# Mixture-of-experts FFN: packing only tokens that spike into expert tiles, with tiles beyond the first eight run under a runtime condition

A Trainium2 kernel in Tile, reviewed for correctness before it was run.

## The reference

~~~python
import numpy as np
import jax
import jax.numpy as jnp
def _softmax(x, axis=-1):
    return jax.nn.softmax(x, axis=axis)
def _gelu(x):
    return jax.nn.gelu(x, approximate=True)
def _silu(x):
    return jax.nn.silu(x)
def _sigmoid(x):
    return jax.nn.sigmoid(x)
def _layernorm(x, axis=-1, eps=1e-05):
    m = jnp.mean(x, axis=axis, keepdims=True)
    v = jnp.var(x, axis=axis, keepdims=True)
    return (x - m) / jnp.sqrt(v + eps)
def _scatter_add(tgt, idx, src, axis=0):
    return tgt.at[idx].add(src)
def _segment_sum(src, seg, n):
    return jax.ops.segment_sum(src, seg, n)
kernel_name = 'mk_adaln_ffn_d1_seqx_r4_637a3e'
def setup_inputs(seed: int=0):
    np.random.seed(seed)
    _w = jnp.asarray
    def _rec_inputs():
        import jax
        import jax.numpy as jnp
        _rk = jax.random.key(seed)
        x = -0.000125 + 0.9999 * jax.random.normal(jax.random.fold_in(_rk, 1), (32, 64, 256), jnp.float32)
        _lenS = 64 - jax.random.randint(jax.random.fold_in(_rk, 7), (32,), 0, max(1, 64 // 4) + 1, jnp.int32)
        _lenS2 = 64 - jax.random.randint(jax.random.fold_in(_rk, 8), (32,), 0, max(1, 64 // 4) + 1, jnp.int32)
        cond_1024 = jax.random.uniform(jax.random.fold_in(_rk, 11), (32, 256), jnp.float32, 0.0, 0.999927)
        return (x, cond_1024)
    x, cond_1024 = _rec_inputs()
    def _L0_cond_setup():
        import jax, jax.numpy as jnp
        import numpy as np
        DT = 0.001
        key = jax.random.key(seed)
        k1, k2 = jax.random.split(key)
        inputs = jax.random.normal(k1, (16, 512, 256), dtype=jnp.float32)
        initial_state = jax.random.uniform(k2, (16, 256), dtype=jnp.float32)
        return {'inputs': inputs, 'initial_state': initial_state}
    _L0_cond_all = _L0_cond_setup()
    _L0_cond_in = {k: v for k, v in _L0_cond_all.items() if k in ()}
    del _L0_cond_all
    def _L0_ffn_setup():
        import jax, jax.numpy as jnp
        import numpy as np
        HID, FFN, E, K = (256, 1024, 8, 2)
        CAP_FACTOR = 1.25
        key = jax.random.key(seed)
        k1, k2, k3, k4 = jax.random.split(key, 4)
        B, T = (4, 512)
        x = jax.random.normal(k1, (B, T, HID), dtype=jnp.float32)
        router_w = jax.random.normal(k2, (E, HID), dtype=jnp.float32) * 0.02
        w1 = jax.random.normal(k3, (E, HID, FFN), dtype=jnp.float32) * 0.02
        w2 = jax.random.normal(k4, (E, FFN, HID), dtype=jnp.float32) * 0.02
        return {'x': x, 'router_w': router_w, 'w1': w1, 'w2': w2}
    _L0_ffn_all = _L0_ffn_setup()
    _L0_ffn_in = {k: v for k, v in _L0_ffn_all.items() if k in ('router_w', 'w1', 'w2')}
    del _L0_ffn_all
    return {'x': x, 'cond_1024': cond_1024, 'L0_ffn_router_w': _L0_ffn_in['router_w'], 'L0_ffn_w1': _L0_ffn_in['w1'], 'L0_ffn_w2': _L0_ffn_in['w2']}
def reference(x, cond_1024, L0_ffn_router_w, L0_ffn_w1, L0_ffn_w2):
    import jax
    import jax.numpy as jnp
    def _L0_cond_ref(inputs, initial_state):
        import jax, jax.numpy as jnp
        import numpy as np
        DT = 0.001
        rates = jax.nn.relu(inputs) * DT
        c = initial_state[:, None, :] + jnp.cumsum(rates, axis=1)
        fl = jnp.floor(c)
        prev = jnp.concatenate([jnp.floor(initial_state)[:, None, :], fl[:, :-1, :]], axis=1)
        spikes = fl - prev
        return spikes / DT
    def _L0_ffn_ref(x, router_w, w1, w2):
        import jax, jax.numpy as jnp
        import numpy as np
        HID, FFN, E, K = (256, 1024, 8, 2)
        CAP_FACTOR = 1.25
        B, T, H = x.shape
        N = B * T
        x_flat = x.reshape(N, H)
        C = max(1, int(CAP_FACTOR * N / E * K))
        logits = x_flat @ router_w.T
        probs = jax.nn.softmax(logits, axis=-1)
        top_v, top_i = jax.lax.top_k(probs, K)
        top_v = top_v / jnp.sum(top_v, axis=-1, keepdims=True)
        out = jnp.zeros_like(x_flat)
        for k in range(K):
            eid = top_i[:, k]
            gate = top_v[:, k]
            onehot = jax.nn.one_hot(eid, E, dtype=jnp.int32)
            pos = jnp.take_along_axis(jnp.cumsum(onehot, axis=0), eid[:, None], axis=1)[:, 0] - 1
            keep = pos < C
            slot = jnp.where(keep, eid * C + pos, E * C)
            buf = jnp.zeros((E * C + 1, H), dtype=x.dtype).at[slot].add(x_flat * keep[:, None].astype(x.dtype))
            expert_in = buf[:E * C].reshape(E, C, H)
            h = jax.nn.gelu(jnp.einsum('ech,ehf->ecf', expert_in, w1), approximate=False)
            y = jnp.einsum('ecf,efh->ech', h, w2)
            tok = y.reshape(E * C, H)[jnp.minimum(slot, E * C - 1)]
            out = out + tok * (gate * keep.astype(x.dtype))[:, None]
        return out.reshape(B, T, H)
    x = x + _L0_ffn_ref(_L0_cond_ref(x, cond_1024), L0_ffn_router_w, L0_ffn_w1, L0_ffn_w2)
    return x
_drawn_inputs = setup_inputs
def setup_inputs(seed=0):
    import zlib
    import numpy as np
    out = dict(_drawn_inputs(seed))
    spreads = {}
    factors = {}
    for name, (base, spread) in spreads.items():
        noise = np.random.default_rng([zlib.crc32(name.encode()), seed]).standard_normal(out[name].shape)
        drawn = base * np.exp(spread * noise) if base else spread * noise
        out[name] = jnp.asarray(drawn.astype(out[name].dtype))
    for name, factor in factors.items():
        out[name] = (out[name] * factor).astype(out[name].dtype)
    return out
~~~

## The kernel before

This version passed the check below.

~~~python
from contextlib import ExitStack
import concourse.bass as bass
import concourse.tile as tile
from concourse import mybir
from concourse._compat import with_exitstack
from concourse.masks import make_identity, make_upper_triangular
F32 = mybir.dt.float32
I32 = mybir.dt.int32
U32 = mybir.dt.uint32
AF = mybir.ActivationFunctionType
ALU = mybir.AluOpType
AX = mybir.AxisListType
PSUM = bass.MemoryType.PSUM
DT = 0.001
INV_DT = 999.99995
TINY = 2.0**-126
CAP_FACTOR = 1.25
@with_exitstack
def adaln_ffn_kernel(
    ctx: ExitStack,
    tc: tile.TileContext,
    x: bass.AP,
    cond: bass.AP,
    router_w: bass.AP,
    w1: bass.AP,
    w2: bass.AP,
    out: bass.AP,
):
    nc = tc.nc
    P = 128
    B, T, H = x.shape
    E, _, FF = w1.shape
    K = 2
    N = B * T
    NB = N // P
    HC = H // P
    FC = FF // P
    WE = HC * FF
    assert WE == FC * H
    CAP = max(1, int(CAP_FACTOR * N / E * K))
    NT = (K * N + E * (P - 1)) // P
    MAXT = -(-min(K * CAP, N) // P)
    GB = 4
    NG = NB // GB
    BG = GB * P // T
    xf = x.rearrange("b t h -> (b t) h").rearrange("(i p) h -> p i h", p=P)
    of = out.rearrange("b t h -> (b t) h").rearrange("(i p) h -> p i h", p=P)
    const = ctx.enter_context(tc.tile_pool(name="const", bufs=1))
    wpool = ctx.enter_context(tc.tile_pool(name="weights", bufs=1))
    dram = ctx.enter_context(tc.tile_pool(name="dram", bufs=1, space=bass.MemoryType.DRAM))
    x_sb = const.tile([P, NB, H], F32, name="x_sb")
    for g in range(NG):
        nc.sync.dma_start(x_sb[:, g * GB : (g + 1) * GB, :], xf[:, g * GB : (g + 1) * GB, :])
    cond_sb = const.tile([B, H], F32, name="cond_sb")
    nc.scalar.dma_start(cond_sb, cond)
    rw_sb = const.tile([E, H], F32, name="rw_sb")
    nc.scalar.dma_start(rw_sb, router_w)
    w1_sb = wpool.tile([P, E * WE], F32, name="w1_sb")
    w2_sb = wpool.tile([P, E * WE], F32, name="w2_sb")
    for e in range(E):
        nc.sync.dma_start(
            w1_sb[:, e * WE : (e + 1) * WE].rearrange("p (c f) -> p c f", c=HC),
            w1[e].rearrange("(c p) f -> p c f", p=P),
        )
        nc.sync.dma_start(
            w2_sb[:, e * WE : (e + 1) * WE].rearrange("p (c h) -> p c h", c=FC),
            w2[e].rearrange("(c p) h -> p c h", p=P),
        )
    spk_dram = dram.tile([N, H], F32, name="spk_dram")
    y_dram = dram.tile([NT * P, H], F32, name="y_dram")
    ident = const.tile([P, P], F32, name="ident")
    make_identity(nc, ident)
    tri = const.tile([P, P], F32, name="tri")
    make_upper_triangular(nc, tri)
    trib = const.tile([P, P], F32, name="trib")
    make_upper_triangular(nc, trib)
    for j in range(P // T - 1):
        nc.gpsimd.memset(trib[j * T : (j + 1) * T, (j + 1) * T :], 0.0)
    ones = const.tile([P, P], F32, name="ones")
    nc.gpsimd.memset(ones, 1.0)
    def iota_f(name, shape, pattern, base=0, channel_multiplier=0):
        t_i = const.tile(shape, I32, name=name + "_i")
        nc.gpsimd.iota(t_i, pattern=pattern, base=base, channel_multiplier=channel_multiplier)
        t_f = const.tile(shape, F32, name=name)
        nc.vector.tensor_copy(t_f, t_i)
        return t_f
    iota_p = iota_f("iota_p", [P, P], [[1, P]])
    iota_t = iota_f("iota_t", [P, NT], [[1, NT]])
    iota_x = iota_f("iota_x", [P, MAXT], [[P, MAXT]])
    tok_id = iota_f("tok_id", [P, NB], [[P, NB]], channel_multiplier=1)
    rev_e = iota_f("rev_e", [P, E], [[-1, E]], base=E)
    slot_u = const.tile([P, K, NB], U32, name="slot_u")
    gate = const.tile([P, K, NB], F32, name="gate")
    idx_u = const.tile([P, NT], U32, name="idx_u")
    off_i = const.tile([P, NT], I32, name="off_i")
    with ExitStack() as s1:
        big = s1.enter_context(tc.tile_pool(name="big", bufs=1))
        work = s1.enter_context(tc.tile_pool(name="work", bufs=2))
        ps_c = s1.enter_context(tc.tile_pool(name="ps_c", bufs=2, space=PSUM))
        ps_t = s1.enter_context(tc.tile_pool(name="ps_t", bufs=2, space=PSUM))
        ps_1 = s1.enter_context(tc.tile_pool(name="ps_1", bufs=1, space=PSUM))
        initT = big.tile([P, HC, B], F32, name="initT")
        rwT = big.tile([P, HC, E], F32, name="rwT")
        for c in range(HC):
            tp = ps_t.tile([P, 512], F32, tag="tp", name=f"tpi{c}")
            nc.tensor.transpose(tp[:, :B], cond_sb[:, c * P : (c + 1) * P], ident[:B, :B])
            nc.vector.tensor_copy(initT[:, c, :], tp[:, :B])
            tp = ps_t.tile([P, 512], F32, tag="tp", name=f"tpr{c}")
            nc.tensor.transpose(tp[:, :E], rw_sb[:, c * P : (c + 1) * P], ident[:E, :E])
            nc.vector.tensor_copy(rwT[:, c, :], tp[:, :E])
        lg_ps = ps_1.tile([P, NB, E], F32, name="lg_ps")
        for g in range(NG):
            rates = work.tile([P, GB, H], F32, name="rates")
            nc.vector.tensor_scalar(
                rates, x_sb[:, g * GB : (g + 1) * GB, :], 0.0, DT, ALU.max, ALU.mult
            )
            spk = work.tile([P, HC, GB * P], F32, name="spk")
            for c in range(HC):
                cs = ps_c.tile([P, BG, T], F32, name="cs")
                csf = cs.rearrange("p b t -> p (b t)")
                for i in range(GB):
                    nc.tensor.matmul(
                        csf[:, i * P : (i + 1) * P],
                        rates[:, i, c * P : (c + 1) * P],
                        trib,
                        start=True,
                        stop=True,
                    )
                ini = initT[:, c, g * BG : (g + 1) * BG].unsqueeze(2)
                acc = work.tile([P, BG, T + 1], F32, name="acc")
                nc.vector.tensor_copy(acc[:, :, 0:1], ini)
                nc.vector.tensor_tensor(acc[:, :, 1:], cs, ini.to_broadcast([P, BG, T]), ALU.add)
                rnd = work.tile([P, BG, T + 1], I32, name="rnd")
                nc.vector.tensor_copy(rnd, acc)
                above = work.tile([P, BG, T + 1], F32, name="above")
                nc.vector.tensor_tensor(above, rnd, acc, ALU.is_gt)
                fl = acc
                nc.vector.tensor_tensor(fl, rnd, above, ALU.subtract)
                nc.vector.tensor_tensor(
                    spk[:, c, :].rearrange("p (b t) -> p b t", t=T),
                    fl[:, :, 1:],
                    fl[:, :, :T],
                    ALU.subtract,
                )
                nc.scalar.mul(spk[:, c, :], spk[:, c, :], INV_DT)
            spt = work.tile([P, GB, H], F32, name="spt")
            for i in range(GB):
                for c in range(HC):
                    nc.tensor.matmul(
                        lg_ps[:, g * GB + i, :],
                        spk[:, c, i * P : (i + 1) * P],
                        rwT[:, c, :],
                        start=(c == 0),
                        stop=(c == HC - 1),
                    )
                tp = ps_t.tile([P, 512], F32, tag="tp", name=f"tps{g}_{i}")
                for c in range(HC):
                    nc.tensor.transpose(
                        tp[:, c * P : (c + 1) * P], spk[:, c, i * P : (i + 1) * P], ident
                    )
                nc.scalar.copy(spt[:, i, :], tp[:, :H])
            nc.scalar.dma_start(
                spk_dram[g * GB * P : (g + 1) * GB * P, :].rearrange("(i p) h -> p i h", p=P), spt
            )
        def bc(ap, n):
            return ap.unsqueeze(2).to_broadcast([P, ap.shape[1], n])
        pr = big.tile([P, NB, E], F32, name="pr")
        red = big.tile([P, NB], F32, name="red")
        nc.vector.tensor_reduce(red, lg_ps, AX.X, ALU.max)
        nc.vector.tensor_tensor(pr, lg_ps, bc(red, E), ALU.subtract)
        nc.scalar.activation(pr, pr, AF.Exp)
        nc.vector.tensor_reduce(red, pr, AX.X, ALU.add)
        nc.vector.reciprocal(red, red)
        nc.vector.tensor_tensor(pr, pr, bc(red, E), ALU.mult)
        prf = pr.rearrange("p b e -> p (b e)")
        nc.vector.scalar_tensor_tensor(prf, prf, TINY, prf, ALU.is_ge, ALU.mult)
        oh = big.tile([P, K, NB, E], F32, name="oh")
        top = big.tile([P, K, NB], F32, name="top")
        tmp = big.tile([P, NB, E], F32, name="tmp")
        rev_bc = rev_e.unsqueeze(1).to_broadcast([P, NB, E])
        for k in range(K):
            nc.vector.tensor_reduce(top[:, k, :], pr, AX.X, ALU.max)
            nc.vector.tensor_tensor(tmp, pr, bc(top[:, k, :], E), ALU.is_equal)
            nc.vector.tensor_tensor(tmp, tmp, rev_bc, ALU.mult)
            nc.vector.tensor_reduce(red, tmp, AX.X, ALU.max)
            nc.vector.tensor_tensor(oh[:, k], tmp, bc(red, E), ALU.is_equal)
            if k < K - 1:
                ohf = oh[:, k].rearrange("p b e -> p (b e)")
                nc.vector.scalar_tensor_tensor(prf, ohf, -2.0, prf, ALU.mult, ALU.add)
        nc.vector.tensor_tensor(red, top[:, 0, :], top[:, 1, :], ALU.add)
        nc.vector.reciprocal(red, red)
        nc.vector.tensor_tensor(top, top, red.unsqueeze(1).to_broadcast([P, K, NB]), ALU.mult)
        ohf = oh.rearrange("p k b e -> p (k b e)")
        cum_ps = ps_1.tile([P, K * NB * E], F32, name="cum_ps")
        nc.tensor.matmul(cum_ps, tri, ohf, start=True, stop=True)
        tot_ps = ps_1.tile([P, K, NB, E], F32, name="tot_ps")
        nc.tensor.matmul(
            tot_ps.rearrange("p k b e -> p (k b e)"), ones, ohf, start=True, stop=True
        )
        tot = big.tile([P, K, NB, E], F32, name="tot")
        nc.vector.tensor_copy(tot, tot_ps)
        sums = tot
        d = 1
        while d < NB:
            nxt = big.tile([P, K, NB, E], F32, name=f"sums{d}")
            for k in range(K):
                nc.vector.tensor_copy(nxt[:, k, :d], sums[:, k, :d])
                nc.vector.tensor_tensor(nxt[:, k, d:], sums[:, k, d:], sums[:, k, : NB - d], ALU.add)
            sums, d = nxt, 2 * d
        pos = big.tile([P, K, NB, E], F32, name="pos")
        posf = pos.rearrange("p k b e -> p (k b e)")
        nc.vector.tensor_tensor(posf, sums.rearrange("p k b e -> p (k b e)"), tot.rearrange("p k b e -> p (k b e)"), ALU.subtract)
        nc.vector.tensor_tensor(posf, cum_ps, posf, ALU.add)
        nc.vector.tensor_tensor(posf, posf, ohf, ALU.mult)
        place = big.tile([P, K * NB], F32, name="place")
        nc.vector.tensor_reduce(place, pos.rearrange("p k b e -> p (k b) e"), AX.X, ALU.add)
        keep = big.tile([P, K * NB], F32, name="keep")
        nc.vector.tensor_scalar(keep, place, float(CAP), None, ALU.is_le)
        nc.vector.tensor_tensor(
            gate.rearrange("p k b -> p (k b)"), top.rearrange("p k b -> p (k b)"), keep, ALU.mult
        )
        kept = big.tile([P, K, E], F32, name="kept")
        nc.vector.tensor_scalar(kept, sums[:, :, NB - 1, :], float(CAP), None, ALU.min)
        rows = big.tile([P, E], F32, name="rows")
        nc.vector.tensor_tensor(rows, kept[:, 0, :], kept[:, 1, :], ALU.add)
        over = big.tile([P, E, MAXT], F32, name="over")
        nc.vector.tensor_tensor(
            over, bc(rows, MAXT), iota_x.unsqueeze(1).to_broadcast([P, E, MAXT]), ALU.is_gt
        )
        ntile = big.tile([P, E], F32, name="ntile")
        nc.vector.tensor_reduce(ntile, over, AX.X, ALU.add)
        ends = ntile
        d = 1
        while d < E:
            nxt = big.tile([P, E], F32, name=f"ends{d}")
            nc.vector.tensor_copy(nxt[:, :d], ends[:, :d])
            nc.vector.tensor_tensor(nxt[:, d:], ends[:, d:], ends[:, : E - d], ALU.add)
            ends, d = nxt, 2 * d
        base = big.tile([P, K, E], F32, name="base")
        nc.vector.tensor_tensor(base[:, 0, :], ends, ntile, ALU.subtract)
        nc.vector.tensor_scalar(base[:, 0, :], base[:, 0, :], float(P), None, ALU.mult)
        nc.vector.tensor_tensor(base[:, 1, :], base[:, 0, :], kept[:, 0, :], ALU.add)
        past = big.tile([P, NT, E], F32, name="past")
        nc.vector.tensor_tensor(
            past, ends.unsqueeze(1).to_broadcast([P, NT, E]), bc(iota_t, E), ALU.is_le
        )
        texp = big.tile([P, NT], F32, name="texp")
        nc.vector.tensor_reduce(texp, past, AX.X, ALU.add)
        nc.vector.tensor_scalar(off_i, texp, float(E - 1), float(WE), ALU.min, ALU.mult)
        for k in range(K):
            nc.vector.tensor_tensor(
                pos[:, k], oh[:, k], base[:, k, :].unsqueeze(1).to_broadcast([P, NB, E]), ALU.mult
            )
        slot = big.tile([P, K * NB], F32, name="slot")
        nc.vector.tensor_reduce(slot, pos.rearrange("p k b e -> p (k b) e"), AX.X, ALU.add)
        nc.vector.scalar_tensor_tensor(slot, slot, -1.0, place, ALU.add, ALU.add)
        nc.vector.tensor_tensor(slot, slot, keep, ALU.mult)
        slot_f = slot_u.rearrange("p k b -> p (k b)")
        nc.vector.tensor_copy(slot_f, slot)
        part_i = big.tile([P, K * NB], I32, name="part_i")
        nc.vector.tensor_scalar(part_i, slot_f.bitcast(I32), P - 1, None, ALU.bitwise_and)
        part = big.tile([P, K * NB], F32, name="part")
        nc.vector.tensor_copy(part, part_i)
        tl = big.tile([P, K * NB], F32, name="tl")
        nc.vector.tensor_tensor(tl, slot, part, ALU.subtract)
        nc.vector.tensor_scalar(tl, tl, 1.0 / P, 1.0, ALU.mult, ALU.add)
        nc.vector.tensor_tensor(tl, tl, keep, ALU.mult)
        nc.vector.tensor_scalar(tl, tl, -1.0, None, ALU.add)
        hit = big.tile([P, K * NB, NT], F32, name="hit")
        nc.vector.tensor_tensor(
            hit, iota_t.unsqueeze(1).to_broadcast([P, K * NB, NT]), bc(tl, NT), ALU.is_equal
        )
        idx_ps = ps_1.tile([P, NT], F32, name="idx_ps")
        for j in range(K * NB):
            i = j % NB
            sel = work.tile([P, P], F32, name="sel")
            nc.vector.tensor_scalar(
                sel, iota_p, part[:, j : j + 1], tok_id[:, i : i + 1], ALU.is_equal, ALU.mult
            )
            nc.tensor.matmul(
                idx_ps, sel, hit[:, j, :], start=(j == 0), stop=(j == K * NB - 1)
            )
        nc.vector.tensor_copy(idx_u, idx_ps)
    with ExitStack() as s2:
        xp = s2.enter_context(tc.tile_pool(name="xp", bufs=4))
        hp = s2.enter_context(tc.tile_pool(name="hp", bufs=2))
        yp = s2.enter_context(tc.tile_pool(name="yp", bufs=3))
        ps_x = s2.enter_context(tc.tile_pool(name="ps_x", bufs=1, space=PSUM))
        ps_h = s2.enter_context(tc.tile_pool(name="ps_h", bufs=3, space=PSUM))
        ps_ht = s2.enter_context(tc.tile_pool(name="ps_ht", bufs=2, space=PSUM))
        ps_y = s2.enter_context(tc.tile_pool(name="ps_y", bufs=2, space=PSUM))
        def first(t):
            xg = xp.tile([P, H], F32, name="xg")
            nc.gpsimd.indirect_dma_start(
                out=xg,
                out_offset=None,
                in_=spk_dram[:, :],
                in_offset=bass.IndirectOffsetOnAxis(ap=idx_u[:, t : t + 1], axis=0),
            )
            off = nc.values_load(
                off_i[0:1, t : t + 1],
                engines=[mybir.EngineType.PE],
                min_val=0,
                max_val=(E - 1) * WE,
                skip_runtime_bounds_check_because="the expert's index is clamped to E - 1",
            )
            xt_ps = ps_x.tile([P, HC, P], F32, name="xt_ps")
            for c in range(HC):
                nc.tensor.transpose(xt_ps[:, c, :], xg[:, c * P : (c + 1) * P], ident)
            xt = xp.tile([P, HC, P], F32, name="xt")
            nc.vector.tensor_copy(xt, xt_ps)
            h = hp.tile([P, FF], F32, name="h")
            for f in range(FF // 512):
                h_ps = ps_h.tile([P, 512], F32, name="h_ps")
                for c in range(HC):
                    nc.tensor.matmul(
                        h_ps,
                        xt[:, c, :],
                        w1_sb[:, bass.ds(off + (c * FF + f * 512), 512)],
                        start=(c == 0),
                        stop=(c == HC - 1),
                    )
                nc.scalar.activation(h[:, f * 512 : (f + 1) * 512], h_ps, AF.Gelu)
            return t, off, h
        def second(t, off, h):
            ht = hp.tile([P, FC, P], F32, name="ht")
            for f in range(FF // 512):
                ht_ps = ps_ht.tile([P, 4, P], F32, name="ht_ps")
                for j in range(4):
                    fc = 4 * f + j
                    nc.tensor.transpose(ht_ps[:, j, :], h[:, fc * P : (fc + 1) * P], ident)
                nc.vector.tensor_copy(ht[:, 4 * f : 4 * f + 4, :], ht_ps)
            y_ps = ps_y.tile([P, H], F32, name="y_ps")
            for fc in range(FC):
                nc.tensor.matmul(
                    y_ps,
                    ht[:, fc, :],
                    w2_sb[:, bass.ds(off + fc * H, H)],
                    start=(fc == 0),
                    stop=(fc == FC - 1),
                )
            y = yp.tile([P, H], F32, name="y")
            nc.scalar.copy(y, y_ps)
            nc.sync.dma_start(y_dram[t * P : (t + 1) * P, :], y)
        pending = None
        for t in range(NT):
            nxt = first(t)
            if pending is not None:
                second(*pending)
            pending = nxt
        second(*pending)
    with tc.tile_pool(name="op", bufs=4) as op:
        for i in range(NB):
            acc = x_sb[:, i, :]
            for k in range(K):
                yk = op.tile([P, H], F32, tag=f"yk{k}", name=f"yk{k}_{i}")
                nc.gpsimd.indirect_dma_start(
                    out=yk,
                    out_offset=None,
                    in_=y_dram[:, :],
                    in_offset=bass.IndirectOffsetOnAxis(ap=slot_u[:, k, i : i + 1], axis=0),
                )
                res = op.tile([P, H], F32, tag=f"res{k}", name=f"res{k}_{i}")
                nc.vector.scalar_tensor_tensor(
                    res, yk, gate[:, k, i : i + 1], acc, ALU.mult, ALU.add
                )
                acc = res
            nc.sync.dma_start(of[:, i, :], acc)
_INS = ["x", "cond_1024", "L0_ffn_router_w", "L0_ffn_w1", "L0_ffn_w2"]
_OUTS = [((32, 64, 256), "float32")]
def kernel(**inputs):
    import numpy as _np
    import concourse.bacc as _bacc
    import concourse.tile as _tile
    from concourse import mybir as _mybir
    from concourse.bass_utils import run_bass_kernel_spmd as _run
    nc = _bacc.Bacc("TRN2", target_bir_lowering=False, num_devices=1)
    arrays, args = {}, []
    for name in _INS:
        a = _np.ascontiguousarray(inputs[name])
        arrays[f"in_{name}_dram"] = a
        args.append(nc.dram_tensor(f"in_{name}_dram", a.shape, _mybir.dt.from_np(a.dtype), kind="ExternalInput").ap())
    for i, (shape, dtype) in enumerate(_OUTS):
        dt = _mybir.dt.from_np(_np.dtype(dtype))
        args.append(nc.dram_tensor(f"out_{i}_dram", shape, dt, kind="ExternalOutput").ap())
    with _tile.TileContext(nc) as tc:
        adaln_ffn_kernel(tc, *args)
    r = _run(nc, [arrays], core_ids=[0])
    got = tuple(r.results[0][f"out_{i}_dram"] for i in range(len(_OUTS)))
    return got[0]
~~~

## The change

A token without spikes has an all-zero FFN input and so contributes nothing, yet the earlier version packed such tokens into expert tiles and ran all 39. This version marks live tokens and computes two sets of expert positions in one pass. Positions over all tokens decide the capacity drop as the reference does, and positions over live tokens decide where rows are packed. Eight tiles always run, and the other 31 run only if the packed rows need them. Scratch buffers are shared or halved to make room for the doubled routing tables.

~~~diff
--- before.py
+++ after.py
@@ -38,9 +38,9 @@
     WE = HC * FF
     assert WE == FC * H
     CAP = max(1, int(CAP_FACTOR * N / E * K))
     NT = (K * N + E * (P - 1)) // P
-    MAXT = -(-min(K * CAP, N) // P)
+    MAXT = -(-N // P)
     GB = 4
     NG = NB // GB
     BG = GB * P // T
     xf = x.rearrange("b t h -> (b t) h").rearrange("(i p) h -> p i h", p=P)
@@ -92,8 +92,10 @@
     slot_u = const.tile([P, K, NB], U32, name="slot_u")
     gate = const.tile([P, K, NB], F32, name="gate")
     idx_u = const.tile([P, NT], U32, name="idx_u")
     off_i = const.tile([P, NT], I32, name="off_i")
+    live = const.tile([P, NB], F32, name="live")
+    more_i = const.tile([P, 1], I32, name="more_i")
     with ExitStack() as s1:
         big = s1.enter_context(tc.tile_pool(name="big", bufs=1))
         work = s1.enter_context(tc.tile_pool(name="work", bufs=2))
         ps_c = s1.enter_context(tc.tile_pool(name="ps_c", bufs=2, space=PSUM))
@@ -158,8 +160,11 @@
                     nc.tensor.transpose(
                         tp[:, c * P : (c + 1) * P], spk[:, c, i * P : (i + 1) * P], ident
                     )
                 nc.scalar.copy(spt[:, i, :], tp[:, :H])
+            nc.vector.tensor_reduce(
+                live[:, g * GB : (g + 1) * GB], spt, AX.X, ALU.max, apply_absolute_value=True
+            )
             nc.scalar.dma_start(
                 spk_dram[g * GB * P : (g + 1) * GB * P, :].rearrange("(i p) h -> p i h", p=P), spt
             )
         def bc(ap, n):
@@ -189,39 +194,50 @@
                 nc.vector.scalar_tensor_tensor(prf, ohf, -2.0, prf, ALU.mult, ALU.add)
         nc.vector.tensor_tensor(red, top[:, 0, :], top[:, 1, :], ALU.add)
         nc.vector.reciprocal(red, red)
         nc.vector.tensor_tensor(top, top, red.unsqueeze(1).to_broadcast([P, K, NB]), ALU.mult)
-        ohf = oh.rearrange("p k b e -> p (k b e)")
-        cum_ps = ps_1.tile([P, K * NB * E], F32, name="cum_ps")
-        nc.tensor.matmul(cum_ps, tri, ohf, start=True, stop=True)
-        tot_ps = ps_1.tile([P, K, NB, E], F32, name="tot_ps")
+        V = 2
+        nc.vector.tensor_scalar(live, live, 0.0, None, ALU.is_gt)
+        ohv = big.tile([P, V, K, NB, E], F32, name="ohv")
+        nc.vector.tensor_copy(ohv[:, 0].rearrange("p k b e -> p (k b e)"), oh.rearrange("p k b e -> p (k b e)"))
+        for k in range(K):
+            nc.vector.tensor_tensor(ohv[:, 1, k], oh[:, k], bc(live, E), ALU.mult)
+        ohvf = ohv.rearrange("p v k b e -> p (v k b e)")
+        cum_ps = ps_1.tile([P, V * K * NB * E], F32, name="cum_ps")
+        nc.tensor.matmul(cum_ps, tri, ohvf, start=True, stop=True)
+        tot_ps = ps_1.tile([P, V * K, NB, E], F32, name="tot_ps")
         nc.tensor.matmul(
-            tot_ps.rearrange("p k b e -> p (k b e)"), ones, ohf, start=True, stop=True
-        )
-        tot = big.tile([P, K, NB, E], F32, name="tot")
+            tot_ps.rearrange("p k b e -> p (k b e)"), ones, ohvf, start=True, stop=True
+        )
+        tot = big.tile([P, V * K, NB, E], F32, name="tot")
         nc.vector.tensor_copy(tot, tot_ps)
         sums = tot
         d = 1
+        other = [big.tile([P, V * K, NB, E], F32, name=f"sums{i}") for i in range(2)]
         while d < NB:
-            nxt = big.tile([P, K, NB, E], F32, name=f"sums{d}")
-            for k in range(K):
-                nc.vector.tensor_copy(nxt[:, k, :d], sums[:, k, :d])
+            nxt = other[0]
+            other.reverse()
+            nc.vector.tensor_copy(nxt[:, :, :d], sums[:, :, :d])
+            for k in range(V * K):
                 nc.vector.tensor_tensor(nxt[:, k, d:], sums[:, k, d:], sums[:, k, : NB - d], ALU.add)
             sums, d = nxt, 2 * d
-        pos = big.tile([P, K, NB, E], F32, name="pos")
-        posf = pos.rearrange("p k b e -> p (k b e)")
+        pos = big.tile([P, V, K * NB, E], F32, name="pos")
+        posf = pos.rearrange("p v b e -> p (v b e)")
         nc.vector.tensor_tensor(posf, sums.rearrange("p k b e -> p (k b e)"), tot.rearrange("p k b e -> p (k b e)"), ALU.subtract)
         nc.vector.tensor_tensor(posf, cum_ps, posf, ALU.add)
-        nc.vector.tensor_tensor(posf, posf, ohf, ALU.mult)
-        place = big.tile([P, K * NB], F32, name="place")
-        nc.vector.tensor_reduce(place, pos.rearrange("p k b e -> p (k b) e"), AX.X, ALU.add)
-        keep = big.tile([P, K * NB], F32, name="keep")
-        nc.vector.tensor_scalar(keep, place, float(CAP), None, ALU.is_le)
+        nc.vector.tensor_tensor(posf, posf, ohvf, ALU.mult)
+        place = big.tile([P, V, K * NB], F32, name="place")
+        nc.vector.tensor_reduce(
+            place.rearrange("p v b -> p (v b)"), pos.rearrange("p v b e -> p (v b) e"), AX.X, ALU.add
+        )
+        keep = big.tile([P, K, NB], F32, name="keep")
+        keepf = keep.rearrange("p k b -> p (k b)")
+        nc.vector.tensor_scalar(keepf, place[:, 0], float(CAP), None, ALU.is_le)
+        nc.vector.tensor_tensor(keep, keep, live.unsqueeze(1).to_broadcast([P, K, NB]), ALU.mult)
         nc.vector.tensor_tensor(
-            gate.rearrange("p k b -> p (k b)"), top.rearrange("p k b -> p (k b)"), keep, ALU.mult
-        )
-        kept = big.tile([P, K, E], F32, name="kept")
-        nc.vector.tensor_scalar(kept, sums[:, :, NB - 1, :], float(CAP), None, ALU.min)
+            gate.rearrange("p k b -> p (k b)"), top.rearrange("p k b -> p (k b)"), keepf, ALU.mult
+        )
+        kept = sums[:, K:, NB - 1, :]
         rows = big.tile([P, E], F32, name="rows")
         nc.vector.tensor_tensor(rows, kept[:, 0, :], kept[:, 1, :], ALU.add)
         over = big.tile([P, E, MAXT], F32, name="over")
         nc.vector.tensor_tensor(
@@ -235,8 +251,9 @@
             nxt = big.tile([P, E], F32, name=f"ends{d}")
             nc.vector.tensor_copy(nxt[:, :d], ends[:, :d])
             nc.vector.tensor_tensor(nxt[:, d:], ends[:, d:], ends[:, : E - d], ALU.add)
             ends, d = nxt, 2 * d
+        nc.vector.tensor_scalar(more_i, ends[:, E - 1 : E], float(E), 0.0, ALU.subtract, ALU.max)
         base = big.tile([P, K, E], F32, name="base")
         nc.vector.tensor_tensor(base[:, 0, :], ends, ntile, ALU.subtract)
         nc.vector.tensor_scalar(base[:, 0, :], base[:, 0, :], float(P), None, ALU.mult)
         nc.vector.tensor_tensor(base[:, 1, :], base[:, 0, :], kept[:, 0, :], ALU.add)
@@ -246,16 +263,17 @@
         )
         texp = big.tile([P, NT], F32, name="texp")
         nc.vector.tensor_reduce(texp, past, AX.X, ALU.add)
         nc.vector.tensor_scalar(off_i, texp, float(E - 1), float(WE), ALU.min, ALU.mult)
+        slots = big.tile([P, K, NB, E], F32, name="slots")
         for k in range(K):
             nc.vector.tensor_tensor(
-                pos[:, k], oh[:, k], base[:, k, :].unsqueeze(1).to_broadcast([P, NB, E]), ALU.mult
+                slots[:, k], oh[:, k], base[:, k, :].unsqueeze(1).to_broadcast([P, NB, E]), ALU.mult
             )
         slot = big.tile([P, K * NB], F32, name="slot")
-        nc.vector.tensor_reduce(slot, pos.rearrange("p k b e -> p (k b) e"), AX.X, ALU.add)
-        nc.vector.scalar_tensor_tensor(slot, slot, -1.0, place, ALU.add, ALU.add)
-        nc.vector.tensor_tensor(slot, slot, keep, ALU.mult)
+        nc.vector.tensor_reduce(slot, slots.rearrange("p k b e -> p (k b) e"), AX.X, ALU.add)
+        nc.vector.scalar_tensor_tensor(slot, slot, -1.0, place[:, 1], ALU.add, ALU.add)
+        nc.vector.tensor_tensor(slot, slot, keepf, ALU.mult)
         slot_f = slot_u.rearrange("p k b -> p (k b)")
         nc.vector.tensor_copy(slot_f, slot)
         part_i = big.tile([P, K * NB], I32, name="part_i")
         nc.vector.tensor_scalar(part_i, slot_f.bitcast(I32), P - 1, None, ALU.bitwise_and)
@@ -263,23 +281,27 @@
         nc.vector.tensor_copy(part, part_i)
         tl = big.tile([P, K * NB], F32, name="tl")
         nc.vector.tensor_tensor(tl, slot, part, ALU.subtract)
         nc.vector.tensor_scalar(tl, tl, 1.0 / P, 1.0, ALU.mult, ALU.add)
-        nc.vector.tensor_tensor(tl, tl, keep, ALU.mult)
+        nc.vector.tensor_tensor(tl, tl, keepf, ALU.mult)
         nc.vector.tensor_scalar(tl, tl, -1.0, None, ALU.add)
-        hit = big.tile([P, K * NB, NT], F32, name="hit")
-        nc.vector.tensor_tensor(
-            hit, iota_t.unsqueeze(1).to_broadcast([P, K * NB, NT]), bc(tl, NT), ALU.is_equal
-        )
         idx_ps = ps_1.tile([P, NT], F32, name="idx_ps")
         for j in range(K * NB):
             i = j % NB
+            if i == 0:
+                hit = big.tile([P, NB, NT], F32, tag="hit", name=f"hit{j}")
+                nc.vector.tensor_tensor(
+                    hit,
+                    iota_t.unsqueeze(1).to_broadcast([P, NB, NT]),
+                    bc(tl[:, j : j + NB], NT),
+                    ALU.is_equal,
+                )
             sel = work.tile([P, P], F32, name="sel")
             nc.vector.tensor_scalar(
                 sel, iota_p, part[:, j : j + 1], tok_id[:, i : i + 1], ALU.is_equal, ALU.mult
             )
             nc.tensor.matmul(
-                idx_ps, sel, hit[:, j, :], start=(j == 0), stop=(j == K * NB - 1)
+                idx_ps, sel, hit[:, i, :], start=(j == 0), stop=(j == K * NB - 1)
             )
         nc.vector.tensor_copy(idx_u, idx_ps)
     with ExitStack() as s2:
         xp = s2.enter_context(tc.tile_pool(name="xp", bufs=4))
@@ -341,15 +363,25 @@
                 )
             y = yp.tile([P, H], F32, name="y")
             nc.scalar.copy(y, y_ps)
             nc.sync.dma_start(y_dram[t * P : (t + 1) * P, :], y)
-        pending = None
-        for t in range(NT):
-            nxt = first(t)
-            if pending is not None:
-                second(*pending)
-            pending = nxt
-        second(*pending)
+        def ffn(tiles):
+            pending = None
+            for t in tiles:
+                nxt = first(t)
+                if pending is not None:
+                    second(*pending)
+                pending = nxt
+            second(*pending)
+        ffn(range(E))
+        more = nc.values_load(
+            more_i[0:1, 0:1],
+            min_val=0,
+            max_val=NT - E,
+            skip_runtime_bounds_check_because="it is clamped from below, and no expert's rows exceed its tokens",
+        )
+        with tc.If(more > 0):
+            ffn(range(E, NT))
     with tc.tile_pool(name="op", bufs=4) as op:
         for i in range(NB):
             acc = x_sb[:, i, :]
             for k in range(K):
~~~

## The check

The check is the build for the chip, then a run in the instruction-level simulator with its race detector on. The run must end, and the outputs must be finite and agree with the reference within bounds. The ways it can end:

A. it passes
B. a data race: two accesses to the same memory (SBUF, PSUM or DRAM) that nothing orders, a PSUM bank conflict among them
C. a semaphore race: a wait that different increments can meet, or an increment or clear that is not ordered with a wait and can change what the wait sees
D. deadlock or hang: instructions wait on each other for ever, whether the build finds the cycle, the simulator stops, or the run times out
E. NaN or inf turns up in an output or on the way
F. wrong values: finite, but they differ from the reference by more than the check allows
G. a read of memory that was never written or still holds another tile's data, or an access out of bounds
H. the build refuses the kernel: no space, an operand or instruction that the hardware rules do not allow, or a check of the builder such as low-precision accumulation
I. the chip stops the program with an error

## The review, before the run

Sizes: N = 2048, NB = 16, E = 8, K = 2, CAP = 640, NT = 39, and MAXT is now 16.

**Unwritten rows of `y_dram` (first risk).** If the block is skipped, rows 1024 to 4991 are never written.
- The final gather uses `slot_u`. Dead or dropped tokens have `keepf` = 0, so they read row 0, which `ffn(range(E))` always writes, and their gate is 0.
- Live kept tokens read below `ends[E-1] * 128`. The block is skipped only when `ends[E-1] <= 8`, so those rows are below 1024.
- A sequence of 64 steps accumulates about 0.0255, so roughly 209 of the 8192 (batch, channel) pairs spike. That is about 52 rows per expert and one tile each, so `more` should be 0.
- A simulator that checked the whole `y_dram[:, :]` view instead of the gathered rows would object, which seems unlikely.

**SBUF space (second risk).** Bytes per partition:
- `const` takes about 22.8 KB and the weights 131072, together 153888.
- `work` takes 38080. `big` takes 19360, including `ohv`, `tot`, `sums0`, `sums1` and `pos` at 2048 each and `hit` at 2496.
- The total is 211328 against 212992 (208 KiB, the usable figure on the Trainium skill's SBUF page). It fits with 1664 to spare. An unsplit `hit` would not fit.

**PSUM.** `cum_ps` and `tot_ps` are each 2·2·16·8 = 512 fp32, exactly one bank and one legal matmul width. Stage one uses 2 + 2 + 4 = 8 banks. Stage two is unchanged at 8.

**Buffer reuse.**
- `other.reverse()` makes `nxt` go s0, s1, s0, s1 for d = 1, 2, 4, 8. From d = 2 on the source is the other buffer, `tot` stays intact for the subtraction, and `kept` views the final s1, which nothing overwrites.
- `hit` has one slot for two tiles. `hit16` waits for matmuls 0 to 15, which need only `hit0` and earlier `sel` tiles, so there is no cycle.
- `spt` gains a VectorE reader beside the DMA. Tile tracks both before a slot is reused.

**Routing arithmetic.**
- `live` comes from `spt` as [token, block], matching `oh`. Exact zeros survive the transpose.
- `keepf` tests `place[:, 0]`, the count over all tokens, then multiplies by `live`. The reference's capacity drop is preserved, including dead tokens that fill expert 0 and expert 1.
- Packing uses `place[:, 1]` and live counts. A live but dropped token leaves an empty row whose index is 0, which is harmless.
- A token's two experts differ, so an expert has at most 2048 rows and MAXT = 16 covers it. The tile total stays at or below 39.
- For a dead token on expert 0, slot is (0 − 1 + 0)·0 = −0.0, which converts to 0. Its `tl` becomes −1, so `hit` never matches it.
- `slots` replaces the former overwrite of `pos`, with the same shape as `oh`.

**Conditional block.**
- `more_i` is max(ends − 8, 0) in int32, written by VectorE before `values_load`. No engine list is given, so every engine should hold the condition.
- `pending` is drained by `second(*pending)` before the branch and again inside it. No tile is carried across the boundary.
- Pools open outside the block. Tile schedules the block as a unit and supplies its semaphores on both paths.
- The gathers follow the block, and the access to `y_dram[:, :]` depends on every traced write.

**Operands.** `tensor_copy(nxt[:, :, :d], ...)` has three free dimensions. No VectorE instruction takes two PSUM inputs, and all operands start at partition 0. `apply_absolute_value=True` is the only new keyword and reads as a normal reduction option.

The place that deserves the least trust is `with tc.If(more > 0)` together with the partly written `y_dram`. The SBUF total comes next.

Chances: A 83%, B 2%, C 2%, D 3%, E 1%, F 2%, G 3%, H 3%, I 1%.

Forecast: A.

## The result

The version passed the check.

## An earlier try

An earlier version of this change was refused by the build:

~~~text
ValueError: Not enough space for pool "work" with 37.1875 kb per partition, max_allocated=0 in MemoryType.SB. There was 32.21875 kb per partition left
  Pool allocated at kernel.py:100
  line 413, in kernel: adaln_ffn_kernel(tc, *args)
~~~

From that version to this one:

~~~diff
--- before.py
+++ after.py
@@ -212,8 +212,10 @@
         nc.vector.tensor_copy(tot, tot_ps)
         sums = tot
         d = 1
+        other = [big.tile([P, V * K, NB, E], F32, name=f"sums{i}") for i in range(2)]
         while d < NB:
-            nxt = big.tile([P, V * K, NB, E], F32, name=f"sums{d}")
+            nxt = other[0]
+            other.reverse()
             nc.vector.tensor_copy(nxt[:, :, :d], sums[:, :, :d])
             for k in range(V * K):
                 nc.vector.tensor_tensor(nxt[:, k, d:], sums[:, k, d:], sums[:, k, : NB - d], ALU.add)
@@ -282,19 +284,23 @@
         nc.vector.tensor_scalar(tl, tl, 1.0 / P, 1.0, ALU.mult, ALU.add)
         nc.vector.tensor_tensor(tl, tl, keepf, ALU.mult)
         nc.vector.tensor_scalar(tl, tl, -1.0, None, ALU.add)
-        hit = big.tile([P, K * NB, NT], F32, name="hit")
-        nc.vector.tensor_tensor(
-            hit, iota_t.unsqueeze(1).to_broadcast([P, K * NB, NT]), bc(tl, NT), ALU.is_equal
-        )
         idx_ps = ps_1.tile([P, NT], F32, name="idx_ps")
         for j in range(K * NB):
             i = j % NB
+            if i == 0:
+                hit = big.tile([P, NB, NT], F32, tag="hit", name=f"hit{j}")
+                nc.vector.tensor_tensor(
+                    hit,
+                    iota_t.unsqueeze(1).to_broadcast([P, NB, NT]),
+                    bc(tl[:, j : j + NB], NT),
+                    ALU.is_equal,
+                )
             sel = work.tile([P, P], F32, name="sel")
             nc.vector.tensor_scalar(
                 sel, iota_p, part[:, j : j + 1], tok_id[:, i : i + 1], ALU.is_equal, ALU.mult
             )
             nc.tensor.matmul(
-                idx_ps, sel, hit[:, j, :], start=(j == 0), stop=(j == K * NB - 1)
+                idx_ps, sel, hit[:, i, :], start=(j == 0), stop=(j == K * NB - 1)
             )
         nc.vector.tensor_copy(idx_u, idx_ps)
     with ExitStack() as s2:
~~~

## Which parts matter

Each of these was run through the same check:

- the change without its part at lines 42 to 42 (from `MAXT = -(-min(K * CAP, N) // P)`) of the kernel before: passed the check
- the change without its part at lines 281 to 351 (from `idx_ps, sel, hit[:, j, :], start=(j == 0), stop=(j == K * NB - 1)`) of the kernel before: was refused by the build ("IndexError: index 16 for dimension 1 is out of range [0, 16) for [128, 16, 39]. Note bass does not support negative indexing. /   line 409, in kernel: adaln_ffn_kernel(tc, *args) /   line 303, in adaln_ffn_kernel: idx_ps, sel, hit[:, j, :], start=(j == 0), stop=(j == K * NB - 1)")

## Why

**SBUF space is the place where evidence decides.** The earlier try was refused: pool "work" needed 37.1875 kb and 32.21875 kb were left. In bytes that is 38080 against 32992, a shortfall of 5088.

Two edits followed. Four doubling buffers of 2048 bytes became two (`for i in range(2)`), which saves 4096. `hit` went from 32·39·4 = 4992 bytes to 16·39·4 = 2496, which saves 2496. Counted from the tile shapes, neither saving alone reaches 5088. Together they give 6592 and leave about 1504 bytes.

**Two-buffer scan.** `nxt = other[0]` followed by `other.reverse()` gives s0, s1, s0, s1 for d = 1, 2, 4, 8, so no step reads the buffer it writes. `tot` is never a destination of the scan, so the later `sums - tot` is sound. `kept = sums[:, K:, NB - 1, :]` views the last s1, which nothing rewrites. Without the reverse, every trip would write s0, and from the second trip on the shifted add would run in place (not run).

**One `hit` slot, two tiles.** The second tile is first written at j = 16. The readers of the first are the matmuls of j = 0 to 15, all earlier in code, so the slot can be released. The index must follow the smaller tile. Keeping `hit[:, j, :]` was refused with "index 16 for dimension 1 is out of range [0, 16)". That run stopped at this line, so it says nothing about the conditional block reverted with it.

**Two counts with different duties.** `keepf` is taken from `place[:, 0]`, the count over all tokens. A dead token has equal logits and goes to experts 0 and 1, so those queues pass CAP = 640 largely on dead tokens. The reference then drops later live tokens there. Testing capacity with `place[:, 1]` would keep them (not run). Packing uses `place[:, 1]` with the live totals, so rows and bases agree. The slice `K:` picks the live half because `ohv` is laid out v before k.

**Skipped rows of `y_dram`.** `more_i` is max(`ends` − 8, 0), so the block is skipped only when all packed rows lie below 8·128 = 1024. `ffn(range(E))` always writes those rows. Dead and dropped tokens get slot 0 and gate 0. The kernel passes in a simulator that fills unwritten memory with NaN, which agrees with this. A test that skipped at nine tiles would leave live rows unwritten (not run).

**PSUM.** `cum_ps` and `tot_ps` each hold 2·2·16·8 = 512 fp32, exactly one bank. Stage one uses 2 + 2 + 4 = 8 banks.

**MAXT.** Without the clip at CAP, an expert can hold up to 2048 live rows, hence 16 tiles. The old formula gives 10, and the run with it passed. That agrees with the estimate below of about 209 spikes, which cannot put more than 1280 rows on an expert. The new value guards other inputs.

**What is not settled.** No output shows the value of `more`. About 209 spikes are expected, near 52 rows per expert, so the block was probably skipped. The pass shows that it builds. It does not show that the 31 tiles inside give right values.

## On a chip

The pass does not settle, for other inputs, how the table-based `AF.Exp` and `AF.Gelu` shift near-tied expert choices or output values; the Trainium skill's page "ScalarE: Activation LUTs" reports exp errors measured up to 165 ULP for inputs in [1, 2). Whether the conditional block behaves on a chip when it is taken rests on nothing shown.

## The review in hindsight

The forecast was right. The deciding step was following the skipped rows to their readers: "The block is skipped only when `ends[E-1] <= 8`, so those rows are below 1024", together with dead and dropped tokens reading row 0 with gate 0.

The space count was also the right worry. It put "work" at 38080 bytes, exactly the 37.1875 kb in the tool message, and "An unsplit `hit` would not fit" agrees with the earlier refusal: 1504 bytes spare is less than 2496.

One small flaw: "It fits with 1664 to spare" is 160 bytes above the 1504 that follows from the message and the tile shapes. The verdict does not change, but the sum of tiles and the 208 KiB limit were taken as exact.

The review expected `more` to be 0 but did not draw the consequence that a pass would then leave the inside of the block unexercised.

## What to carry to other kernels

When a change widens a table, total the SBUF per pool in bytes and compare the shortfall with each saving; here neither saving alone was enough. When a tile is split to save space, change every index into it in the same edit. When work moves under a runtime condition, trace every later read of its output on the skipped path. A pass, even with a part reverted, speaks only for the paths and sizes the inputs reach, as the run with the old `MAXT` shows.
